# A change to a kernel

A Trainium2 kernel in raw Bass. Each change is traced through the code before it is run; then its result is given, and at the end why.

## The inputs

From the reference program:

~~~python
kernel_name = 'mk_hybrid_d2_jaxref_r8_12bae8'
~~~

The reference program's inputs, by name, type and shape:

~~~text
L0_attn_a_x: float32 [2, 512, 512]
L0_attn_a_w_q: float32 [512, 512]
L0_attn_a_w_k: float32 [512, 512]
L0_attn_a_w_v: float32 [512, 512]
L0_attn_a_w_o: float32 [512, 512]
L0_attn_b_W_in: float32 [2048, 512]
L0_attn_b_conv_w: float32 [1024, 4]
L0_attn_b_conv_b: float32 [1024]
L0_attn_b_W_x: float32 [64, 1024]
L0_attn_b_W_dt: float32 [1024, 32]
L0_attn_b_b_dt: float32 [1024]
L0_attn_b_A_log: float32 [1024, 16]
L0_attn_b_D: float32 [1024]
L0_attn_b_W_out: float32 [512, 1024]
L0_ffn_w_gate: float32 [1376, 512]
L0_ffn_b_gate: float32 [1376]
L0_ffn_w_up: float32 [1376, 512]
L0_ffn_b_up: float32 [1376]
L0_ffn_w_down: float32 [512, 1376]
L0_ffn_b_down: float32 [512]
L1_attn_a_wq: float32 [4096, 512]
L1_attn_a_wk: float32 [1024, 512]
L1_attn_a_wv: float32 [1024, 512]
L1_attn_a_wo: float32 [512, 4096]
L1_attn_b_w_gate: float32 [1376, 512]
L1_attn_b_w_up: float32 [1376, 512]
L1_attn_b_w_down: float32 [512, 1376]
L1_ffn_route_w: float32 [8, 512]
L1_ffn_A: float32 [8, 16, 512]
L1_ffn_Bw: float32 [8, 512, 16]
~~~

## The kernel

This version passes the check below. Parts that the changes do not touch are left out, as marked.

~~~python
from contextlib import ExitStack
import numpy as np
import concourse.bass as bass
from concourse import mybir
F32 = mybir.dt.float32
F32R = mybir.dt.float32r
I32 = mybir.dt.int32
BF16 = mybir.dt.bfloat16
ALU = mybir.AluOpType
ACT = mybir.ActivationFunctionType
AX = mybir.AxisListType
P = 128
B, L, H = 2, 512, 512
TT, HC = L // P, H // P
INTER = 1376
FK = -(-INTER // P)
D_IN, N_ST, R_DT, K_CONV = 1024, 16, 32, 4
DT = D_IN // P
A_HEADS, A_DK = 32, 16
G_KV, G_REP, G_HD = 8, 4, 128
GH = G_KV * G_REP
SYS, IMG = 35, 107
E, R_LORA = 8, 16
# ... lines 24 to 29 stand in the diff
LN_EPS, RMS_EPS = 1e-5, 1e-6
RING, RING_IN = 8, 4
HL = L // 2
QS = 8
def unit_names():
# ... lines 35 to 38 left out
    names += [("gv", i) for i in range(2 * HC)] + [("gk", g) for g in range(G_KV)]
    names += [(w, h) for h in range(G_KV * G_REP) for w in ("gq", "go")]
# ... lines 41 to 44 left out
def schedule():
# ... lines 46 to 56 left out
    def mix(a, c):
        out, done = [], 0
        for n, item in enumerate(a):
            out.append(item)
            want = (n + 1) * len(c) // len(a)
            out += c[done:want]
            done = want
# ... lines 64 to 75 left out
def item_units(item):
# ... lines 77 to 86 left out
        return [("mx", i) for i in range(DT)]
    if kind == "mback":
        i = item[2]
        return ([("mg", i)] if i < DT else []) + ([("mo", i - 1)] if i else [])
# ... lines 91 to 100 stand in the diff
    if kind == "topk":
        return [(w, j, c) for j in range(len(TK_W)) for w in ("tg", "tu") for c in range(HC)] + [("td", k) for k in range(FK)]
    return []
def attention_banks():
# ... lines 105 to 122 left out
CONST, CONST_W = columns([("ident", P), ("mask", P), ("key_scale", P), ("cos", L), ("sin", L), ("rev", E)])
# ... lines 124 to 133 left out
g_v g_v_kept g_k g_q g_swap g_cos g_rot g_roped g_q_high g_k_split g_q_split g_scores g_shift g_exp g_p g_turned g_pT_act g_pT_dve
g_values g_hi g_lo g_out
l_h l_read l_wh l_turned l_kept l_out
k_bits k_cand k_count k_gate k_up k_silu k_up_kept k_abs k_masked k_turned k_hi k_lo k_acc
""".split()
def added_by_row(items):
    per = dict(attn_out=TT, gqa=TT * G_KV, lora=TT, topk=TT)
    total, done = 0, {}
    for it in items:
        n = per.get(it[0], 0)
# ... lines 144 to 146 left out
        done[it[1]] = total if n else done.get(it[1], 0)
    return done
def hybrid_layers(nc, x_d, units_d, const_d, small_d, bdown_d, out_d):
# ... lines 150 to 154 left out
    for it in items:
        first_unit.append(n)
        n += len(item_units(it))
    with ExitStack() as ctx:
# ... lines 159 to 183 left out
        f_g = sb("f_g", [P, 512])
        f_s = sb("f_s", [P, 512])
# ... lines 186 to 190 left out
        def cut(stage, words, parts=1, dt=F32):
            at = cuts.get(stage, 0)
            cuts[stage] = at + words
            base, size = areas["rows" if stage in ("n", "l") else "stages"]
            assert cuts[stage] <= size, (stage, cuts[stage])
            t = nc.alloc_sbuf_tensor_at(f"{stage}_{at}", [P, words * 4 // mybir.dt.size(dt)], dt, offset=base + 4 * at, align_bytes=4)
            return t[:, :] if parts == 1 else t[:, :].rearrange("p (a c) -> p a c", a=parts)
# ... lines 198 to 218 left out
        m_pad = cut("m_front", 2 * 516, 2)
        m_acc = cut("m_front", 1024, 2)
        m_ssmT = cut("m", 512)
        m_ssm, m_sq = cut("m_front", TT * 64, TT), cut("m_front", TT * 64, TT)
# ... lines 223 to 229 stand in the diff
        g_s0 = cut("g", P)
        g_pr = cut("g", TT * (TT + 1) // 2 * P)
        g_p = [g_pr[:, t * (t + 1) // 2 * P:(t + 1) * (t + 2) // 2 * P] for t in range(TT)]
        g_bank = [(0, 0), (0, P), (1, 0), (2, 0)]
        g_out_bank = [3, 7, 6, 3]
        a_bank = attention_banks()
        g_pT = cut("g", TT * L, TT)
        g_a_hi, g_a_lo = cut("g", G_REP * L, G_REP, F32R), cut("g", G_REP * L, G_REP, F32R)
        g_max, g_sh, g_sum, g_inv = cut("g", TT), cut("g", TT), cut("g", TT), cut("g", TT)
        k_s, k_u, k_abs = cut("k", TT * INTER, TT), cut("k", TT * INTER, TT), cut("k", TT * INTER, TT)
        k_eq = cut("k", INTER)
        k_junk = cut("k", INTER, 2, BF16)
        k_sign = k_eq[:, :].bitcast(BF16)
# ... lines 243 to 249 stand in the diff
        l_eq, l_rank, l_hot = cut("l", TT * E, TT), cut("l", TT * E, TT), cut("l", TT * E, TT)
        l_max, l_first = cut("l", TT), cut("l", TT)
        ps = ctx.enter_context(nc.psum_tensor("ps", [P, 8, 512], F32))
        def col(name, lo=0, hi=None):
            a, b = (CONST if name in CONST else SMALL)[name]
            t = const if name in CONST else small
            return t[:, a + lo:(a + hi if hi is not None else b)]
        def across(ap, n):
            return ap.unsqueeze(ap.ndim).broadcast_to(list(ap.shape) + [n])
        ident = col("ident")
        stack_d = nc.dram_tensor("stack_scratch", (B, 2, 4, A_HEADS, A_DK, L), F32, kind="Internal").ap()
        bc_d = nc.dram_tensor("bc_scratch", (B, 2 * N_ST, L), F32, kind="Internal").ap()
        def counting(eng, step=None):
            made, seen, uses = {}, {}, {}
            def did(ins, sem=None):
                sem = step if sem is None else sem
                ins.then_inc(sem, 1)
                made[sem.name] = made.get(sem.name, 0) + 1
                eng.wait_ge(sem, made[sem.name])
            def go(ins, sem=None):
                sem = step if sem is None else sem
                ins.then_inc(sem, 1)
                made[sem.name] = made.get(sem.name, 0) + 1
            def own(sem, back):
                if made.get(sem.name, 0) > back:
                    eng.wait_ge(sem, made[sem.name] - back)
            def need(sem, k=1):
                seen[sem.name] = seen.get(sem.name, 0) + k
                eng.wait_ge(sem, seen[sem.name])
            def reuse(name, sem, depth=1, step=1):
                uses[name] = uses.get(name, 0) + 1
                if uses[name] > depth:
                    eng.wait_ge(sem, step * (uses[name] - depth))
# ... lines 283 to 288 left out
            return dict(did=did, go=go, own=own, need=need, reuse=reuse, f_reuse=f_reuse, skip_f=skip_f)
        block = ctx.enter_context(nc.Block())
        @block.sync
        def _(sp):
# ... lines 293 to 310 left out
            for n, it in enumerate(items):
                nxt = first_unit[n] + len(item_units(it))
                b = it[1]
                if it[0] == "attn_qkv":
                    load_units(first_unit[n] + 2 * HC)
                    for qk in range(2):
                        for m in range(HC):
                            for part, sem, src in ((0, s["a_hi"], a_hi), (1, s["a_lo"], a_lo)):
                                c["need"](sem)
                                for r in range(2):
                                    slot = 2 * part + r if qk == 0 else 2 * r + part
# ... lines 322 to 373 left out
                    c["did"](nc.gpsimd.tensor_scalar(w_hi[:, r], raw, 1.0, 1.0, ALU.mult, ALU.mult), s["unit_hi"])
                    c["did"](nc.gpsimd.tensor_tensor(w_lo[:, r], raw, w_hi[:, r].bitcast(F32), ALU.subtract), s["unit_split"])
# ... lines 376 to 387 left out
                        c["did"](nc.gpsimd.tensor_tensor(m_u[:, slot:slot + 2], m_dtx[:, i % 2].unsqueeze(1).broadcast_to([P, 2, HL]),
                                                      m_bc[:, st:st + 2], ALU.mult), s["m_u"])
# ... lines 390 to 397 left out
                        c["did"](nc.gpsimd.tensor_tensor(sw, sw, col("sin"), ALU.mult), s["g_rot"])
# ... lines 399 to 402 left out
                            c["did"](nc.gpsimd.tensor_tensor(g_q_lo[:, r], g_qk[:, r], g_q_hi[:, r].bitcast(F32), ALU.subtract), s["g_q_split"])
# ... lines 404 to 408 left out
        def _(pe):
            c = counting(pe)
            need = c["need"]
            T = nc.tensor
            drains, drained = {}, {}
            at = {"u": 0, "owed": 0, "stacks": [0, 0, 0], "maxima": [0, 0]}
            def claim(bank, sem):
                if bank in drained:
                    pe.wait_ge(*drained[bank])
                drains[sem.name] = drains.get(sem.name, 0) + 1
                drained[bank] = (sem, drains[sem.name])
                return ps[:, bank]
            def mm(out, lhsT, rhs, start, stop, sem=None):
                ins = T.matmul(out, lhsT, rhs, start=start, stop=stop)
                if sem is not None:
                    ins.then_inc(sem, 1)
                elif at["owed"]:
                    ins.then_inc(s["unit_used"], at["owed"])
                    at["owed"] = 0
            def mm3(out, lhi, llo, rhi, rlo, start, stop, sem=None):
                mm(out, llo, rhi, start, False)
                mm(out, lhi, rlo, False, False)
                mm(out, lhi, rhi, False, stop, sem)
            def turn(out, in_, sem=None):
                ins = T.transpose(out, in_, ident)
                if sem is not None:
                    ins.then_inc(sem, 1)
# ... lines 436 to 443 left out
            def project(bank_ap, name, b, sem):
                hi, lo = unit(name)
                for k in range(HC):
                    w = slice(k * P, (k + 1) * P)
                    mm3(bank_ap, hi[:, w], lo[:, w], hT_hi[:, b, k], hT_lo[:, b, k], k == 0, k == HC - 1,
                        sem if k == HC - 1 else None)
                release()
            def rows(bank_ap, names, src_hi, src_lo, t, width, sem):
                for k in range(HC):
                    hi, lo = unit(names[k], k)
                    w = slice(t * P, (t + 1) * P)
                    mm3(bank_ap[:, 0:width], src_hi[:, k, w], src_lo[:, k, w], hi[:, 0:width], lo[:, 0:width],
                        k == 0, k == HC - 1, sem if k == HC - 1 else None)
            def turn_tiles(src, turned, drain):
                for k in range(HC):
                    o = claim(k, drain)
# ... lines 460 to 465 left out
            def attn_qkv(b):
                for w in ("aq", "ak"):
                    for m in range(HC):
                        project(claim(4 + m % 2, s["a_lo"]), (w, m), b, s["a_proj"])
                for t in range(TT):
                    rows(claim(t, s["a_v_kept"]), [("av", k) for k in range(HC)], hT_hi[:, b], hT_lo[:, b], t, H, s["a_v"])
                release(HC)
                need(s["a_v_kept"], TT)
            def attn_heads(b):
                if b == 0:
                    need(s["a_ones"], 2 * TT + 1)
                for g in range(-A_LEAD, A_HEADS + 2):
                    for r in range(TT):
                        n = g + A_LEAD
                        w = slice(r * P, (r + 1) * P)
                        if n < A_HEADS:
# ... lines 482 to 485 left out
                            mm(claim(a_bank[n, r], s["a_max"]), a_q[0:64, slot, w], a_k[0:64, slot], True, True, s["a_scores"])
                        if r == 1 and turns_maxima(g):
                            j = (g + 1) // 2
                            need(s["a_max_split"])
                            turn(claim(a_bank["maxima", j], s["a_max_rows"])[0:16, 0:P], a_max_hl[:, j % 2].bitcast(F32), s["a_max_turned"])
                        if 0 <= g < A_HEADS:
# ... lines 492 to 494 left out
                            bank = 2 + r // 2 * 2
                            if r % 2 == 0:
                                if bank + 1 in drained:
                                    pe.wait_ge(*drained[bank + 1])
                                claim(bank, s["a_exp"])
                                drained[bank + 1] = drained[bank]
                            mm(ps[:, bank + r % 2], a_k[0:66, g % 6, w], a_q[0:66, g % 6], True, True, s["a_scores_T"] if r % 2 else None)
                        if 0 < g <= A_HEADS:
                            head = g - 1
                            bank, rows_at = 6 + head // 4 % 2, head % 4 * A_VW
                            if r % 2 == 0:
                                need(s["a_exp"])
                            if (head % 4, r) == (0, 0):
                                claim(bank, s["a_quad_kept"])
                            ins = T.matmul(ps[rows_at:rows_at + A_VW, bank], a_v[:, r, head * A_VW:(head + 1) * A_VW],
                                           a_pT[:, head % 2, r * L:(r + 1) * L], start=r == 0, stop=r == TT - 1,
                                           tile_position=(0, rows_at))
                            if r == TT - 1:
                                ins.then_inc(s["a_values"], 1)
                        if g % 4 == 1 and g > 4 and r == 2:
                            o = claim(6 + (g - 5) // 4 % 2, s["a_normed"])
                            for t in range(TT):
                                turn(o[:, t * P:(t + 1) * P], a_quad[:, t * P:(t + 1) * P], s["a_quad_turned"] if t == TT - 1 else None)
            def attn_out(b):
# ... lines 519 to 521 left out
                for t in range(TT):
                    rows(claim(4 + t % 2, s["x_added"]), [("ao", k) for k in range(HC)], a_oT_hi, a_oT_lo, t, H, s["a_out"])
                release(HC)
            def down(name, k, last, split, acc, kp=P):
                need(split)
                hi, lo = unit(name)
                for t in range(TT):
                    if k == 0:
                        claim(t, s["x_added"])
                    w = slice(t * P, (t + 1) * P)
                    mm3(ps[:, t], f_hi[0:kp, k % 2, w], f_lo[0:kp, k % 2, w], hi[0:kp], lo[0:kp], k == 0, k == last,
                        acc if k == last else None)
                release()
            def fproj(b, k):
                project(claim(4, s["f_gated"]), ("fg", k), b, s["f_gate"])
                project(claim(5, s["f_mul"]), ("fu", k), b, s["f_up"])
            def fdown(b, k):
                down(("fd", k), k, FK - 1, s["f_split"], s["f_acc"])
            def mfront(b):
                for i in range(DT):
                    project(claim(4 + i % 2, s["m_pad"]), ("mx", i), b, s["m_proj"])
                need(s["m_silu"], DT)
                claim(6, s["m_ssm_kept"])
                for t in range(TT):
                    for i in range(DT):
                        mm(ps[:, 6, t * 64:(t + 1) * 64], m_xs[:, i, t * P:(t + 1) * P], col("W_x", i * 64, (i + 1) * 64),
                           i == 0, i == DT - 1, s["m_ssm"] if (t, i) == (TT - 1, DT - 1) else None)
                need(s["m_rows"])
                o = claim(7, s["m_rows_kept"])
# ... lines 551 to 553 left out
            def scan(b, half, i, q):
                def time_step(i):
                    mm(claim(6, s["m_dt_clip"])[:, 0:HL], col("W_dt", i * P, (i + 1) * P)[0:R_DT],
# ... lines 557 to 559 left out
                if q == 0:
                    if i + 1 < DT:
                        time_step(i + 1)
                    claim(7, s["m_y_kept"])
# ... lines 564 to 567 left out
            def mback(b, i):
                if i < DT:
                    project(claim(4 + i % 2, s["f_gated"]), ("mg", i), b, s["f_gate"])
                    drains[s["f_mul"].name] += 1
                if i:
                    down(("mo", i - 1), i - 1, DT - 1, s["f_split"], s["f_acc"])
            def gqa(b):
                for half in range(2):
# ... lines 576 to 584 stand in the diff
                    need(s["g_q_split"])
                    if h % G_REP == 0:
                        need(s["g_k_split"])
                    drains["g_exp"] = drains.get("g_exp", 0) + 1
                    for t in range(TT):
                        bank, at_s = g_bank[t]
                        if t:
                            o = claim(bank, s["g_exp"]) if t > 1 else ps[:, bank]
                        else:
                            o = claim(bank, s["g_exp"])
# ... lines 595 to 602 left out
                def turns(h, t):
                    need(s["g_p"])
                    o = claim(4 + t % 2, s["g_pT_act"] if t else s["g_pT_dve"])
                    for kt in range(t + 1):
                        turn(o[:, kt * P:(kt + 1) * P], g_p[t][:, kt * P:(kt + 1) * P], s["g_turned"] if kt == t else None)
                def values(h):
                    need(s["g_pT_act"], TT - 1)
                    need(s["g_pT_dve"])
                    o = claim(6, s["g_lo"])
                    for kt in range(TT):
                        mm(o[:, kt * P:], g_v[:, kt, h // G_REP * P:(h // G_REP + 1) * P], g_pT[:, kt, kt * P:],
                           kt == 0, kt == TT - 1, s["g_values"] if kt == TT - 1 else None)
                def out_rows(g, tiles):
                    if 0 in tiles:
                        need(s["g_lo"], G_REP)
                    for t in tiles:
                        o = claim(g_out_bank[t], s["x_added"])
                        for r in range(G_REP):
                            hi, lo = unit(("go", g * G_REP + r), r)
                            w = slice(t * P, (t + 1) * P)
                            mm3(o, g_a_hi[:, r, w], g_a_lo[:, r, w], hi, lo, r == 0, r == G_REP - 1,
                                s["g_out"] if r == G_REP - 1 else None)
                    if TT - 1 in tiles:
                        release(G_REP)
                scores(0)
# ... lines 628 to 639 stand in the diff
                        scores(h + 1)
                    if h % G_REP == 0 and h:
                        out_rows(h // G_REP - 1, range(TT - 1))
                values(GH - 1)
                out_rows(G_KV - 1, range(TT))
            def lora(b):
                for t in range(TT):
                    o = claim(4 + t // 2, s["l_read"]) if t % 2 == 0 else ps[:, 4 + t // 2]
# ... lines 648 to 652 left out
                o = claim(6, s["l_kept"])
# ... lines 654 to 656 left out
                for t in range(TT):
                    mm(claim(t, s["x_added"]), l_whT[:, t * P:(t + 1) * P], col("Bw"), True, True, s["l_out"])
            def topk(b):
                for j, w in enumerate(TK_W):
                    for kind, sem, drain, bank in (("tg", s["k_gate"], s["k_silu"], 0), ("tu", s["k_up"], s["k_up_kept"], 4)):
                        for t in range(TT):
                            rows(claim(bank + t, drain), [(kind, j, k) for k in range(HC)], hT_hi[:, b], hT_lo[:, b], t, w, sem)
                        release(HC)
                need(s["k_masked"], TT)
                for k in range(FK + 1):
                    if k < FK:
                        kp = min(P, INTER - k * P)
                        o = claim(4 + k % 2, s["k_lo"])
                        for t in range(TT):
                            turn(o[0:kp, t * P:(t + 1) * P], k_s[:, t, k * P:k * P + kp], s["k_turned"] if t == TT - 1 else None)
                    if k:
                        down(("td", k - 1), k - 1, FK - 1, s["k_lo"], s["k_acc"], min(P, INTER - (k - 1) * P))
# ... lines 674 to 682 left out
        def _(act):
            c = counting(act, s["act_step"])
            did, go, need, reuse = c["did"], c["go"], c["need"], c["reuse"]
            A = nc.scalar.activation
            heads_done = {"a": 0, "g": 0, "swap": 0, "counts": 0}
# ... lines 688 to 721 left out
            def fmul(b, k):
                need(s["f_gate"])
                reuse("f_g", s["f_mul"])
                did(A(f_g[:, :], ps[:, 4], ACT.Silu, bias=col("b_gate", k, k + 1)), s["f_gated"])
# ... lines 726 to 739 left out
            def scan(b, half, i, q):
                def time_step(i):
                    need(s["m_dt_pre"])
                    reuse("m_e", s["m_dt_sub"])
                    bias = col("b_dt", i, i + 1)
# ... lines 745 to 756 left out
            def mback(b, i):
                if i < DT:
                    need(s["f_gate"])
                    reuse("f_g", s["f_mul"])
                    did(A(f_g[:, :], ps[:, 4 + i % 2], ACT.Silu), s["f_gated"])
            def gqa(b):
                for half in range(2):
# ... lines 764 to 771 stand in the diff
                    did(A(sw[0:64, :], ps[64:128, bank], ACT.Copy), s["g_swap"])
                    did(A(sw[64:128, :], ps[0:64, bank], ACT.Copy), s["g_swap"])
                def exp(t):
                    bank, at_s = g_bank[t]
                    if t % 2 == 0:
                        need(s["g_shift"])
                    if heads_done["g"]:
                        act.wait_ge(s["g_turned"], heads_done["g"] * TT)
                    did(A(g_p[t], g_s0 if t == 0 else ps[:, bank, at_s:at_s + (t + 1) * P], ACT.Exp, bias=g_sh[:, t:t + 1],
                          scale=G_HD ** -0.5, accum_out=g_sum[:, t:t + 1]), s["g_exp"])
                def keep_turned(t):
                    act.wait_ge(s["g_turned"], heads_done["g"] * TT + t + 1)
                    if heads_done["g"]:
                        act.wait_ge(s["g_values"], heads_done["g"])
                    did(A(g_pT[:, 0:t + 1, t * P:(t + 1) * P], ps[:, 4 + t % 2, 0:(t + 1) * P].rearrange("p (a c) -> p a c", c=P),
                          ACT.Copy), s["g_pT_act"])
                def keep_values(h):
                    need(s["g_values"])
# ... lines 790 to 809 stand in the diff
                need(s["l_turned"])
                did(A(l_whT, ps[:, 6], ACT.Copy), s["l_kept"])
            def topk(b):
                lo = 0
                for w in TK_W:
                    for t in range(TT):
                        need(s["k_gate"])
                        did(A(k_s[:, t, lo:lo + w], ps[:, t, 0:w], ACT.Silu), s["k_silu"])
# ... lines 818 to 829 stand in the diff
                    need(s["k_turned"])
                    c["f_reuse"]()
                    did(A(f_hi[0:kp, k % 2], ps[0:kp, 4 + k % 2], ACT.Copy), s["k_hi"])
            stages = dict(ln=ln, attn_qkv=attn_qkv, attn_heads=attn_heads, attn_out=attn_out, fmul=fmul, mfront=mfront,
# ... lines 834 to 836 left out
            did(A(negA[:, :], col("A_log"), ACT.Exp), s["negA_exp"])
# ... lines 838 to 841 left out
                if it[0] in stages:
                    stages[it[0]](*it[1:])
        @block.vector
        def _(dve):
# ... lines 846 to 852 stand in the diff
                did(V.tensor_tensor(lo, src, hi.bitcast(F32), ALU.subtract), sem)
            def add_rows(b, t, bank):
                did(V.tensor_tensor(x[:, b, t], x[:, b, t], ps[:, bank], ALU.add), s["x_added"])
            def ln(b):
# ... lines 857 to 861 left out
                for t in range(TT):
                    did(V.tensor_scalar(xn[:, t], x[:, b, t], mv[:, t, 0:1], sd[:, t:t + 1], ALU.subtract, ALU.mult), s["ln_rows"])
# ... lines 864 to 876 left out
            def attn_heads(b):
                if b == 0:
                    did(V.memset(a_k[64:66, :, :].bitcast(F32), 1.0), s["a_ones"])
                for g in range(-A_LEAD, A_HEADS + 3):
                    n = g + A_LEAD
                    for r in range(TT):
                        if n < A_HEADS:
# ... lines 884 to 887 left out
                            go(V.reduce_max(a_max[:, n // 2 % 2, k:k + 1], ps[:, a_bank[n, r]], AX.X), s["a_max"])
# ... lines 889 to 893 left out
                        if r == 0 and g > 4 and g % 4 == 2:
# ... lines 895 to 898 left out
                            did(V.tensor_tensor(a_o[:, :, 64 * quad:64 * quad + 64].rearrange("p t (h d) -> p t h d", h=4), o[:, :, :, 0:A_DK],
                                                across(a_inv.rearrange("p (t h) -> p t h", t=TT), A_DK), ALU.mult), s["a_normed"])
                    if n < A_HEADS and n % 2 == 1:
# ... lines 902 to 904 left out
                        did(V.tensor_scalar(hl[:, 0:8], top, -1.0, None, ALU.mult))
                        did(V.scalar_tensor_tensor(hl[:, 8:16], top, -1.0, hl[:, 0:8].bitcast(F32), ALU.mult, ALU.subtract), s["a_max_split"])
# ... lines 907 to 917 left out
            def fmul(b, k):
                if k == 0:
                    for t in range(TT):
                        did(V.tensor_tensor(x[:, b, t], x[:, b, t], bdown[:, :], ALU.add))
                need(s["f_gated"])
                need(s["f_up"])
                did(V.scalar_tensor_tensor(f_s[:, :], ps[:, 5], col("b_up", k, k + 1), f_g[:, :], ALU.add, ALU.mult), s["f_mul"])
                c["f_reuse"]()
                split(f_hi[:, k % 2], f_lo[:, k % 2], f_s[:, :], s["f_split"])
# ... lines 927 to 929 left out
            def mfront(b):
                did(V.memset(m_pad[:, :, 0:K_CONV - 1], 0.0), s["m_pad_zero"])
                for i in range(DT):
# ... lines 933 to 936 left out
                    w = [col("conv_w", i * K_CONV + j, i * K_CONV + j + 1) for j in range(K_CONV)]
                    did(V.tensor_scalar(acc, m_pad[:, i % 2, 0:L], w[0], col("conv_b", i, i + 1), ALU.mult, ALU.add))
                    for j in range(1, K_CONV):
                        did(V.scalar_tensor_tensor(acc, m_pad[:, i % 2, j:j + L], w[j], acc, ALU.mult, ALU.add),
# ... lines 941 to 943 left out
                did(V.tensor_tensor(m_sq, m_ssm, m_ssm, ALU.mult))
                parts = ((0, R_DT), (R_DT, R_DT + N_ST), (R_DT + N_ST, R_DT + 2 * N_ST))
                for k, (lo, hi) in enumerate(parts):
                    ms = m_rms[:, k * TT:(k + 1) * TT]
                    did(V.reduce_sum(ms, m_sq[:, :, lo:hi], AX.X))
                    did(V.tensor_scalar(ms, ms, 1.0 / (hi - lo), None, ALU.mult), s["m_rms_in"] if k == 2 else None)
                need(s["m_rms_sqrt"])
                did(V.reciprocal(m_rms, m_rms))
                for k, (lo, hi) in enumerate(parts):
                    did(V.tensor_tensor(m_ssm[:, :, lo:hi], m_ssm[:, :, lo:hi], across(m_rms[:, k * TT:(k + 1) * TT], hi - lo),
                                        ALU.mult), s["m_rows"] if k == 2 else None)
            def scan(b, half, i, q):
                tokens = slice(half * HL, (half + 1) * HL)
                def time_step_1(i):
                    need(s["m_dt_exp"])
                    go(V.tensor_scalar(m_dt[:, i % 2], ps[:, 6, 0:HL], col("b_dt", i, i + 1), 0.0, ALU.add, ALU.max), s["m_dt_clip"])
                    did(V.tensor_scalar(m_v, m_e, 1.0, 1.0, ALU.add, ALU.subtract))
                    did(V.tensor_tensor(m_v, m_v, m_e, ALU.subtract))
                def time_step_2(i):
# ... lines 963 to 965 left out
                    did(V.tensor_tensor(dt, dt, m_v, ALU.add))
                    did(V.tensor_tensor(m_dtx[:, i % 2], dt, m_xs[:, i, tokens], ALU.mult), s["m_dtx"])
                def skip():
# ... lines 969 to 971 left out
                    did(V.scalar_tensor_tensor(y, y, col("D", pi, pi + 1), ps[:, 7, 0:HL], ALU.mult, ALU.add))
                    did(V.tensor_tensor(y, y, ps[:, 7, HL:L], ALU.add), s["m_y_kept"])
                def times_c(st):
# ... lines 975 to 977 left out
                    if half == 0:
                        at = i * N_ST + st
                        go(V.tensor_copy(m_last[:, at:at + 2].unsqueeze(2), m_h[:, slot:slot + 2, HL - 1:HL]))
                    go(V.tensor_tensor(m_hc[:, slot:slot + 2], m_h[:, slot:slot + 2], m_bc[:, N_ST + st:N_ST + st + 2], ALU.mult), s["m_hc"])
# ... lines 982 to 984 left out
                for st in range(q * QS, (q + 1) * QS, 2):
# ... lines 986 to 988 left out
                    for r in range(2):
                        need(s["m_dA"])
                        at = i * N_ST + st + r
                        go(V.tensor_tensor_scan(m_h[:, slot + r], m_dA[:, slot + r], m_u[:, slot + r],
                                                m_last[:, at:at + 1] if half else 0.0, ALU.mult, ALU.add), s["m_h"])
# ... lines 994 to 1004 left out
                if q == N_ST // QS - 1:
                    held.append((i, tokens))
                    if (half, i) == (1, DT - 1):
                        skip()
            def mback(b, i):
                if i < DT:
                    need(s["f_gated"])
                    did(V.tensor_tensor(f_s[:, :], m_xs[:, i], f_g[:, :], ALU.mult), s["f_mul"])
                    c["f_reuse"]()
                    split(f_hi[:, i % 2], f_lo[:, i % 2], f_s[:, :], s["f_split"])
# ... lines 1015 to 1028 stand in the diff
                    go(V.tensor_scalar(g_kk[:, 0:SYS], g_kk[:, 0:SYS], 0.5, None, ALU.mult))
                    did(V.tensor_scalar(g_kk[:, SYS:IMG], g_kk[:, SYS:IMG], 1.5, None, ALU.mult))
# ... lines 1031 to 1037 stand in the diff
                    return V.reduce_max(g_max[:, t:t + 1], ps[:, bank, at_s:at_s + (t + 1) * P] if src is None else src, AX.X)
                def shifts(t):
                    pair = slice(t, t + 2)
                    did(V.tensor_scalar(g_sh[:, pair], g_max[:, pair], -G_HD ** -0.5, None, ALU.mult), s["g_shift"])
                def norms(t):
                    need(s["g_exp"], 2)
                    did(V.reciprocal(g_inv[:, t:t + 2], g_sum[:, t:t + 2]))
                    go(V.tensor_scalar(g_p[t], g_p[t], g_inv[:, t:t + 1], None, ALU.mult), s["g_p"])
                    go(V.tensor_scalar(g_p[t + 1], g_p[t + 1], g_inv[:, t + 1:t + 2], None, ALU.mult), s["g_p"])
                def keep_turned(t):
                    dve.wait_ge(s["g_turned"], done["g"] * TT + t + 1)
                    if done["g"]:
                        dve.wait_ge(s["g_values"], done["g"])
                    did(V.tensor_copy(g_pT[:, 0:t + 1, t * P:(t + 1) * P],
                                      ps[:, 4 + t % 2, 0:(t + 1) * P].rearrange("p (a c) -> p a c", c=P)), s["g_pT_dve"])
                def values_low(h):
                    need(s["g_hi"])
                    did(V.tensor_tensor(g_a_lo[:, h % G_REP], ps[:, 6], g_a_hi[:, h % G_REP].bitcast(F32), ALU.subtract), s["g_lo"])
# ... lines 1056 to 1064 stand in the diff
                    go(top(1))
                    did(V.tensor_tensor(g_s0, ps[:, 0, 0:P], col("key_scale"), ALU.mult))
                    did(V.tensor_tensor(g_s0, g_s0, col("mask"), ALU.add))
                    did(top(0, g_s0))
                    shifts(0)
                    if adds:
                        add(0)
                    need(s["g_scores"])
                    go(top(2))
# ... lines 1074 to 1079 stand in the diff
                    norms(2)
# ... lines 1081 to 1093 stand in the diff
                    add(t)
            def lora(b):
                need(s["l_h"], 2)
                for r in range(2):
# ... lines 1098 to 1101 left out
                did(V.tensor_tensor(l_rank, l_eq, col("rev").unsqueeze(1).broadcast_to([P, TT, E]), ALU.mult))
                did(V.reduce_max(l_first, l_rank, AX.X))
                did(V.tensor_tensor(l_hot, l_rank, across(l_first, E), ALU.is_equal))
                did(V.tensor_tensor(l_hot, l_hot, across(l_max, E), ALU.mult))
                for t in range(TT):
                    did(V.tensor_tensor(l_wh[:, t].rearrange("p (e r) -> p e r", e=E), l_h[:, t, 0:er].rearrange("p (e r) -> p e r", e=E),
                                        across(l_hot[:, t], R_LORA), ALU.mult), s["l_wh"] if t == TT - 1 else None)
                for t in range(TT):
                    need(s["l_out"])
                    add_rows(b, t, t)
            def topk(b):
                lo = 0
# ... lines 1114 to 1142 stand in the diff
                    did(V.tensor_scalar(k_junk[:, 0], k_abs[:, t], th, None, ALU.is_le, ALU.add, accum_out=k_cnt[:, t:t + 1]))
                    did(V.tensor_scalar(up, k_cnt[:, t:t + 1], TOPK - 0.5, None, ALU.is_lt))
                    did(V.tensor_scalar(k_low, k_t[:, t:t + 1], 0xFFFF, None, ALU.bitwise_and))
                    did(V.tensor_scalar(k_high, k_t[:, t:t + 1], 16, None, ALU.logical_shift_right))
                    did(V.tensor_tensor(k_low, k_low, up, ALU.add))
                    did(V.tensor_scalar(up, k_low, 16, None, ALU.logical_shift_right))
                    did(V.tensor_tensor(k_high, k_high, up, ALU.add))
                    did(V.tensor_scalar(k_low, k_low, 0xFFFF, None, ALU.bitwise_and))
                    did(V.tensor_scalar(k_high, k_high, 16, None, ALU.logical_shift_left))
                    did(V.tensor_tensor(k_t[:, t:t + 1], k_high, k_low, ALU.bitwise_or))
                for t in range(TT):
                    th = thr[:, t:t + 1]
# ... lines 1155 to 1161 stand in the diff
                    did(V.tensor_tensor(k_s[:, t], k_u[:, t], k_eq, ALU.mult), s["k_masked"])
                for k in range(FK):
                    kp = min(P, INTER - k * P)
                    need(s["k_hi"])
# ... lines 1166 to 1177 left out
            did(V.tensor_copy(mask_r[:, :], col("mask")))
            split(ra_hi[:, :], ra_lo[:, :], col("route_A"), None)
            dve.wait_ge(s["negA_exp"], 1)
            did(V.tensor_scalar(negA[:, :], negA[:, :], -1.0, None, ALU.mult), s["consts_ready"])
# ... lines 1182 to 1184 left out
def unit_block(name, w):
    def out_tile(m, rows):
        part = np.zeros((P, H), np.float32)
        part[:rows.shape[0]] = rows
        return part.T.reshape(HC, P, P).transpose(1, 0, 2).reshape(P, HC * P)
    def in_rows(cols):
        part = np.zeros((P, 512), np.float32)
        part[:cols.shape[1], :cols.shape[0]] = cols.T
        return part
    kind, k = name[0], name[1]
    r = slice(k * P, (k + 1) * P)
    if kind in ("aq", "ak", "fg", "fu", "mx", "gq", "gk"):
        src = w[dict(aq="L0_attn_a_w_q", ak="L0_attn_a_w_k", fg="L0_ffn_w_gate", fu="L0_ffn_w_up", mx="L0_attn_b_W_in",
                     gq="L1_attn_a_wq", gk="L1_attn_a_wk")[kind]]
# ... lines 1199 to 1201 left out
    if kind in ("av", "ao", "fd", "mo", "go", "td"):
        src = w[dict(av="L0_attn_a_w_v", ao="L0_attn_a_w_o", fd="L0_ffn_w_down", mo="L0_attn_b_W_out", go="L1_attn_a_wo",
# ... lines 1204 to 1211 left out
def constants():
# ... lines 1213 to 1222 left out
    put("cos", np.cos(ang))
# ... lines 1224 to 1265 left out
~~~

## The check

Each version is built for the chip and then run in the instruction-level simulator with its race detector on. The run must end, and the outputs must be finite and agree with the reference within bounds. A version can fail by a data race, a semaphore race, a deadlock, NaN or inf, wrong values, a read of memory that it has not written, or a refusal by the build. The simulator fills memory that was never written with NaN and refuses most reads of bytes that still belong to an earlier tile.

## Change 1, to the kernel above

~~~diff
--- before.py
+++ after.py
@@ -24,6 +24,7 @@
 EW = E * R_LORA + E
 A_LEAD = 3
 A_VW = 32
+BITS = 5
 ARENA = 19300
 TOPK = INTER // 2
 TK_W = [512, 512, INTER - 1024]
@@ -91,10 +92,10 @@
     if kind == "gqa":
         out = [("gv", i) for i in range(2 * HC)] + [("gk", 0), ("gq", 0), ("gq", 1)]
         for h in range(GH):
+            if h + 2 < GH:
+                out.append(("gq", h + 2))
             if (h + 2) % G_REP == 0 and h + 2 < GH:
                 out.append(("gk", (h + 2) // G_REP))
-            if h + 2 < GH:
-                out.append(("gq", h + 2))
             if h % G_REP == 0 and h:
                 out += [("go", h - G_REP + r) for r in range(G_REP)]
         return out + [("go", GH - G_REP + r) for r in range(G_REP)]
@@ -223,7 +224,7 @@
         m_rms = cut("m_front", 3 * TT)
         g_v = cut("g", TT * 1024, TT)
         g_sw, g_qk, g_kk = cut("g", 1024, 2), cut("g", 1024, 2), cut("g", 512)
-        g_t1 = f_g[:, :]
+        g_kc, g_qc = f_s[:, :], f_g[:, :]
         g_k0_hi, g_k0_lo = cut("g", 2 * P, 2, F32R), cut("g", 2 * P, 2, F32R)
         g_k_hi, g_k_lo = f_hi, f_lo
         g_q_hi, g_q_lo = cut("g", 1024, 2, F32R), cut("g", 1024, 2, F32R)
@@ -243,7 +244,7 @@
         k_sum, k_low, k_high = cut("k", 2), cut("k", 1, 1, I32), cut("k", 1, 1, I32)
         k_cnt, k_drop = cut("k", TT), cut("k", TT)
         k_t, k_cand, k_ok = cut("k", TT, 1, I32), cut("k", TT, 1, I32), cut("k", TT, 1, I32)
-        k_bit = cut("k", 1, 1, I32)
+        k_bit = cut("k", BITS, 1, I32)
         l_h = cut("l", TT * EW, TT)
         l_wh = cut("l", TT * P, TT)
         l_whT = cut("l", L)
@@ -576,9 +577,14 @@
                     for t in range(TT):
                         rows(claim(t, s["g_v_kept"]), [("gv", half * HC + k) for k in range(HC)], hT_hi[:, b], hT_lo[:, b], t, 512, s["g_v"])
                     release(HC)
-                project(claim(3, s["g_cos"]), ("gk", 0), b, s["g_k"])
-                project(claim(7, s["g_cos"]), ("gq", 0), b, s["g_q"])
-                project(claim(7, s["g_cos"]), ("gq", 1), b, s["g_q"])
+                def claim_rope(bank):
+                    o = claim(bank, s["g_swap"])
+                    drains["g_swap"] += 1
+                    drained[bank] = (s["g_swap"], drains["g_swap"])
+                    return o
+                project(claim_rope(3), ("gk", 0), b, s["g_k"])
+                project(claim_rope(7), ("gq", 0), b, s["g_q"])
+                project(claim_rope(7), ("gq", 1), b, s["g_q"])
                 need(s["g_v_kept"], 2 * TT)
                 def scores(h):
                     g = h // G_REP % 2
@@ -628,12 +634,12 @@
                 for h in range(GH):
                     if h % G_REP == 1 and h > 1:
                         out_rows(h // G_REP - 1, [TT - 1])
-                    if (h + 2) % G_REP == 0 and h + 2 < GH:
-                        project(claim(3, s["g_cos"]), ("gk", (h + 2) // G_REP), b, s["g_k"])
-                    if h + 2 < GH:
-                        project(claim(7, s["g_cos"]), ("gq", h + 2), b, s["g_q"])
                     if h:
                         values(h - 1)
+                    if h + 2 < GH:
+                        project(claim_rope(7), ("gq", h + 2), b, s["g_q"])
+                    if (h + 2) % G_REP == 0 and h + 2 < GH:
+                        project(claim_rope(3), ("gk", (h + 2) // G_REP), b, s["g_k"])
                     for t in range(TT):
                         turns(h, t)
                     if h + 1 < GH:
@@ -764,8 +770,8 @@
                     for t in range(TT):
                         need(s["g_v"])
                         did(A(g_v[:, t, half * 512:(half + 1) * 512], ps[:, t], ACT.Copy), s["g_v_kept"])
-                def swap(bank, sem):
-                    need(sem)
+                def swap(bank):
+                    need(s["g_cos"])
                     reuse("g_sw", s["g_roped"], 2)
                     sw = g_sw[:, heads_done["swap"] % 2]
                     heads_done["swap"] += 1
@@ -790,20 +796,23 @@
                     if h % G_REP == 0:
                         reuse("g_a_hi", s["g_out"], 1, TT)
                     did(A(g_a_hi[:, h % G_REP], ps[:, 6], ACT.Copy), s["g_hi"])
-                swap(3, s["g_k"])
-                swap(7, s["g_q"])
-                swap(7, s["g_q"])
+                swap(3)
+                swap(7)
+                swap(7)
                 for h in range(GH):
-                    for t in range(TT):
-                        exp(t)
-                    if (h + 2) % G_REP == 0 and h + 2 < GH:
-                        swap(3, s["g_k"])
-                    if h + 2 < GH:
-                        swap(7, s["g_q"])
+                    exp(0)
+                    exp(1)
                     if h:
                         keep_values(h - 1)
-                    for t in range(1, TT):
-                        keep_turned(t)
+                    exp(2)
+                    exp(3)
+                    keep_turned(1)
+                    if h + 2 < GH:
+                        swap(7)
+                    if (h + 2) % G_REP == 0 and h + 2 < GH:
+                        swap(3)
+                    keep_turned(2)
+                    keep_turned(3)
                     heads_done["g"] += 1
                 keep_values(GH - 1)
             def lora(b):
@@ -818,12 +827,16 @@
                         did(A(k_abs[:, t, lo:lo + w], k_s[:, t, lo:lo + w], ACT.Abs), s["k_abs"])
                     lo += w
                 first = heads_done["counts"]
-                with act.Fori(0, 31) as bit:
-                    act.wait_ge(s["k_cand"], bit + (first // 2 + 1))
+                def one_bit(counts, cands):
+                    act.wait_ge(s["k_cand"], cands + 1)
                     for r in range(2):
                         A(k_sign[:, r * INTER:(r + 1) * INTER], k_abs[:, 2 + r], ACT.Sign, bias=k_cand.bitcast(F32)[:, 2 + r:3 + r], scale=-1.0,
                           accum_out=k_sum[:, r:r + 1]).then_inc(s["k_count"], 1)
-                        act.wait_ge(s["k_count"], bit * 2 + (first + r + 1))
+                    act.wait_ge(s["k_count"], counts + 2)
+                one_bit(first, first // 2)
+                with act.Fori(0, 30 // BITS) as r:
+                    for j in range(BITS):
+                        one_bit(r * (2 * BITS) + (first + 2 + 2 * j), r * BITS + (first // 2 + 1 + j))
                 heads_done["counts"] += 62
                 for k in range(FK):
                     kp = min(P, INTER - k * P)
@@ -846,7 +859,7 @@
             c = counting(dve, s["dve_step"])
             did, go, need, reuse = c["did"], c["go"], c["need"], c["reuse"]
             V = nc.vector
-            done = {"a": 0, "g": 0, "bits": 0, "swap": 0}
+            done = {"a": 0, "g": 0, "bits": 0, "cands": 0, "swap": 0}
             own, held = c["own"], []
             def split(hi, lo, src, sem):
                 did(V.tensor_copy(hi, src))
@@ -1015,14 +1028,15 @@
                 else:
                     add_accumulators(b, s["f_acc"])
             def gqa(b):
-                def rope(out, bank):
-                    need(s["g_swap"], 2)
-                    did(V.tensor_tensor(g_t1, ps[:, bank], col("cos"), ALU.mult), s["g_cos"])
+                def times_cos(out, bank, sem):
+                    need(sem)
+                    did(V.tensor_tensor(out, ps[:, bank], col("cos"), ALU.mult), s["g_cos"])
+                def rope(out, part):
                     need(s["g_rot"])
-                    did(V.tensor_tensor(out, g_t1, g_sw[:, done["swap"] % 2], ALU.add), s["g_roped"])
+                    did(V.tensor_tensor(out, part, g_sw[:, done["swap"] % 2], ALU.add), s["g_roped"])
                     done["swap"] += 1
                 def rope_k(g):
-                    rope(g_kk, 3)
+                    rope(g_kk, g_kc)
                     k0, g = g_kk[:, 0:P], g % 2
                     did(V.tensor_copy(g_k0_hi[:, g], k0))
                     did(V.tensor_tensor(g_k0_lo[:, g], k0, g_k0_hi[:, g].bitcast(F32), ALU.subtract))
@@ -1031,7 +1045,7 @@
                     split(g_k_hi[:, g], g_k_lo[:, g], g_kk, s["g_k_split"])
                 def rope_q(h):
                     reuse("g_qk", s["g_q_split"], 2)
-                    rope(g_qk[:, h % 2], 7)
+                    rope(g_qk[:, h % 2], g_qc)
                     did(V.tensor_copy(g_q_hi[:, h % 2], g_qk[:, h % 2]), s["g_q_high"])
                 def top(t, src=None):
                     bank, at_s = g_bank[t]
@@ -1056,9 +1070,11 @@
                 def add(t):
                     need(s["g_out"])
                     add_rows(b, t, g_out_bank[t])
+                times_cos(g_kc, 3, s["g_k"])
+                times_cos(g_qc, 7, s["g_q"])
                 rope_k(0)
                 rope_q(0)
-                rope_q(1)
+                times_cos(g_qc, 7, s["g_q"])
                 for h in range(GH):
                     adds = h % G_REP == 1 and h > 1
                     need(s["g_scores"])
@@ -1074,6 +1090,8 @@
                     need(s["g_scores"])
                     did(top(3))
                     shifts(2)
+                    if h + 1 < GH:
+                        rope_q(h + 1)
                     norms(0)
                     if adds:
                         add(1)
@@ -1081,13 +1099,15 @@
                     if adds:
                         add(2)
                         add(3)
+                    if (h + 1) % G_REP == 0 and h + 1 < GH:
+                        rope_k((h + 1) // G_REP)
                     if h:
                         values_low(h - 1)
+                    if h + 2 < GH:
+                        times_cos(g_qc, 7, s["g_q"])
+                    if (h + 2) % G_REP == 0 and h + 2 < GH:
+                        times_cos(g_kc, 3, s["g_k"])
                     keep_turned(0)
-                    if (h + 2) % G_REP == 0 and h + 2 < GH:
-                        rope_k((h + 2) // G_REP)
-                    if h + 2 < GH:
-                        rope_q(h + 2)
                     done["g"] += 1
                 values_low(GH - 1)
                 for t in range(TT):
@@ -1114,29 +1134,39 @@
                 for w in TK_W:
                     for t in range(TT):
                         need(s["k_up"])
-                        did(V.tensor_copy(k_u[:, t, lo:lo + w], ps[:, 4 + t, 0:w]), s["k_up_kept"])
+                        need(s["k_silu"])
+                        did(V.tensor_tensor(k_u[:, t, lo:lo + w], ps[:, 4 + t, 0:w], k_s[:, t, lo:lo + w], ALU.mult), s["k_up_kept"])
                     lo += w
                 need(s["k_abs"], TT * len(TK_W))
                 did(V.memset(k_t, 0))
-                did(V.memset(k_bit, 1 << 30))
-                base, base_count = done["bits"], done["bits"] // 4
-                per = 8
-                with dve.Fori(0, 31) as bit:
-                    def step(ins, k):
-                        ins.then_inc(s["k_bits"], 1)
-                        dve.wait_ge(s["k_bits"], bit * per + (base + k + 1))
-                    V.tensor_scalar(k_cand[:, 2:4], k_t[:, 2:4], k_bit, None, ALU.bitwise_or).then_inc(s["k_cand"], 1)
-                    step(V.tensor_scalar(k_cand[:, 0:2], k_t[:, 0:2], k_bit, None, ALU.bitwise_or), 0)
+                for j in range(BITS):
+                    go(V.memset(k_bit[:, j:j + 1], 1 << 30 - j))
+                did(V.memset(k_ok, 0))
+                cands, steps, counts = done["cands"], done["bits"], 2 * done["cands"]
+                def one_bit(j, cands, steps, counts):
+                    V.tensor_scalar(k_cand, k_t, k_bit[:, j:j + 1], None, ALU.bitwise_or).then_inc(s["k_cand"], 1)
+                    dve.wait_ge(s["k_cand"], cands + 1)
                     for t in range(2):
-                        step(V.tensor_scalar(k_junk[:, t], k_abs[:, t], k_cand.bitcast(F32)[:, t:t + 1], None, ALU.is_lt, ALU.add,
-                                             accum_out=k_cnt[:, t:t + 1]), 1 + t)
-                    step(V.tensor_scalar(k_ok[:, 0:2], k_cnt[:, 0:2], TOPK - 0.5, -1.0, ALU.is_lt, ALU.mult), 3)
-                    step(V.scalar_tensor_tensor(k_t[:, 0:2], k_ok[:, 0:2], k_bit, k_t[:, 0:2], ALU.bitwise_and, ALU.bitwise_or), 4)
-                    dve.wait_ge(s["k_count"], bit * 2 + (base_count + 2))
-                    step(V.tensor_scalar(k_ok[:, 2:4], k_sum, 2.0 * TOPK - INTER - 0.5, -1.0, ALU.is_lt, ALU.mult), 5)
-                    step(V.scalar_tensor_tensor(k_t[:, 2:4], k_ok[:, 2:4], k_bit, k_t[:, 2:4], ALU.bitwise_and, ALU.bitwise_or), 6)
-                    step(V.tensor_scalar(k_bit, k_bit, 1, None, ALU.logical_shift_right), 7)
-                done["bits"] += 31 * per
+                        V.tensor_scalar(k_junk[:, t], k_abs[:, t], k_cand.bitcast(F32)[:, t:t + 1], None, ALU.is_lt, ALU.add,
+                                        accum_out=k_cnt[:, t:t + 1]).then_inc(s["k_bits"], 1)
+                    dve.wait_ge(s["k_bits"], steps + 2)
+                    V.tensor_scalar(k_ok[:, 0:2], k_cnt[:, 0:2], TOPK - 0.5, -1.0, ALU.is_lt, ALU.mult).then_inc(s["k_bits"], 1)
+                    dve.wait_ge(s["k_count"], counts + 2)
+                    V.tensor_scalar(k_ok[:, 2:4], k_sum, 2.0 * TOPK - INTER - 0.5, -1.0, ALU.is_lt, ALU.mult).then_inc(s["k_bits"], 1)
+                    dve.wait_ge(s["k_bits"], steps + 4)
+                    V.scalar_tensor_tensor(k_t, k_ok, k_bit[:, j:j + 1], k_t, ALU.bitwise_and, ALU.bitwise_or).then_inc(s["k_bits"], 1)
+                    dve.wait_ge(s["k_bits"], steps + 5)
+                def next_bits(shift, steps):
+                    V.tensor_scalar(k_bit, k_bit, shift, None, ALU.logical_shift_right).then_inc(s["k_bits"], 1)
+                    dve.wait_ge(s["k_bits"], steps + 1)
+                one_bit(0, cands, steps, counts)
+                next_bits(1, steps + 5)
+                with dve.Fori(0, 30 // BITS) as r:
+                    for j in range(BITS):
+                        one_bit(j, r * BITS + (cands + 1 + j), r * (5 * BITS + 1) + (steps + 6 + 5 * j), r * (2 * BITS) + (counts + 2 + 2 * j))
+                    next_bits(BITS, r * (5 * BITS + 1) + (steps + 6 + 5 * BITS))
+                done["cands"] += 31
+                done["bits"] += 6 + 30 // BITS * (5 * BITS + 1)
                 thr = k_t.bitcast(F32)
                 for t in range(2, TT):
                     th, up = thr[:, t:t + 1], k_ok[:, t:t + 1]
@@ -1155,7 +1185,6 @@
                     did(V.tensor_scalar(k_junk[:, 0], k_abs[:, t], th, None, ALU.is_lt, ALU.add, accum_out=k_cnt[:, t:t + 1]))
                     did(V.tensor_scalar(k_drop[:, t:t + 1], k_cnt[:, t:t + 1], -1.0, TOPK + 0.5, ALU.mult, ALU.add))
                     did(V.tensor_scalar(k_eq, k_abs[:, t], th, None, ALU.is_equal))
-                    did(V.tensor_tensor(k_u[:, t], k_u[:, t], k_s[:, t], ALU.mult))
                     did(V.tensor_tensor_scan(k_s[:, t], k_eq, k_eq, 0.0, ALU.add, ALU.max))
                     did(V.scalar_tensor_tensor(k_eq, k_s[:, t], k_drop[:, t:t + 1], k_eq, ALU.is_gt, ALU.mult))
                     did(V.scalar_tensor_tensor(k_eq, k_abs[:, t], th, k_eq, ALU.is_gt, ALU.add))
~~~

### Trace

1. The diff in order.
 - `BITS = 5` is a new constant.
 - `item_units("gqa")`: ("gq", h+2) now precedes ("gk", ...).
 - `g_t1` becomes `g_kc` = f_s and `g_qc` = f_g.
 - `k_bit` grows from 1 to 5 words.
 - PE: `claim_rope` on banks 3 and 7, drained by `g_swap` in place of `g_cos`. In the loop, `values(h-1)` precedes the projections, and q precedes k.
 - ACT `swap`: waits `g_cos`. The gqa loop order becomes exp 0, 1, keep_values, exp 2, 3, keep_turned(1), swaps, keep_turned(2), (3).
 - ACT topk: `one_bit`, one bit ahead of a Fori of 6 rounds by 5.
 - DVE: `cands` added; rope split into `times_cos` and `rope`; `rope_q(h+1)` and `rope_k` moved.
 - DVE topk: `k_u` is the product with `k_s` at evacuation; bit loop rewritten; the late product removed.

2. Space for "k". 3·4·1376 = 16512, k_eq 1376 gives 17888, k_junk 1376 gives 19264, k_sum/k_low/k_high 4 gives 19268, k_cnt/k_drop 8 gives 19276, k_t/k_cand/k_ok 12 gives 19288, k_bit 5 gives 19293 words (77172 bytes). ARENA is 19300 words (77200 bytes). If the unprinted `areas` entry is ARENA, it fits with 7 words over.

3. Unit order. PE after the change takes ("gq", h+2) and then ("gk", (h+2)//4). The list has the same order, and ("go") of group h//4-1 still follows. The tail tile at h%4==1 uses units that are held, released at `TT - 1 in tiles`. Consistent.

4. `claim_rope` counts. `claim` adds one to drains["g_swap"], the next line adds another, and `swap` increments `g_swap` twice. k0 → 2, q0 → 4, q1 → 6. The second claim of bank 7 waits for 4. ACT order is 3, 7, 7, then 7 and 3; PE order is the same. Does DVE finish reading the bank before PE rewrites it? `swap` begins with `need(s["g_cos"])`, so `g_swap` follows the cos product. DVE's `times_cos` order is k0, q0, q1, then q, k, matching ACT. Closed.

5. g_kc and g_qc. g_qc is written by `times_cos` for q(h+2) at DVE trip h, after `rope_q(h+1)` read it in the same trip behind a `did`. g_kc is written at h=2 and read by `rope_k(1)` at h=3, next written at h=6. All on DVE with waits. Closed.

6. g_sw slots. Swap order is k0 q0 q1 q2 q3 q4 k1 q5. Rope order on DVE: k0, q0, then q1 (h=0), q2 (h=1), q3 (h=2), q4 and k1 (h=3), q5 (h=4). The same sequence, so parity agrees. The seventh swap (k1, ACT trip 2) waits g_roped ≥ 5, which is rope_q(3) in DVE trip 2. The GpSimd order of rotations and splits is partly left out; it is not relied on.

7. Topk counts. One `one_bit` gives k_bits +5 (2 counts, 2 ok, 1 k_t). First bit 5, shift 1, then rounds of 26: 6 + 6·26 = 162 = 31·5 + 7. Round r=1, j=2 is bit 8: cands 5+1+2 = 8, counts 10+2+4 = 16 = 2·8, steps 26+6+10 = 42. Before bit 8 there are 8·5 + 2 shifts = 42. Agrees. Last bit: r=5, j=4, cands 30, counts 60. ACT: `r*10 + first+2+2j` gives the same 60. Bit values: 30; then 29..25, and >>5 each round, down to 4..0. Agrees.

8. Topk data. `k_u` reads PSUM bank 4+t and `k_s` behind `need(k_up)` and `need(k_silu)`. Twelve Silu increments meet twelve needs. One PSUM operand and one SBUF operand on DVE, which the Trainium skill's PSUM page permits. The scan overwrites k_s only after the product exists and after `need(s["k_abs"], TT * len(TK_W))`. The two k_junk writes go to different halves. k_sum is rewritten by ACT only after the next k_cand, which follows DVE's k_ok. Closed.

9. The moved `keep_values`. Does ACT waiting there, before exp(2), lean on something behind exp(2)? Trip h=4 first.
 - PE h=4: values(3) does `claim(6, s["g_lo"])`. Then projections, turns, scores(5), and `if h % G_REP == 0 and h: out_rows(h // G_REP - 1, range(TT - 1))`. Tiles 0, 1, 2 take g_out_bank 3, 7, 6, each with `claim(..., s["x_added"])`. So drained[6] = (x_added, X+3), where X is the count before.
 - PE h=5: out_rows(0, [3]) claims bank 3 and waits x_added ≥ X+1. Then values(4): `o = claim(6, s["g_lo"])` waits x_added ≥ X+3.
 
 In trips 1 to 4, no x_added claim sits between consecutive values claims on bank 6.

10. Who gives X+3? DVE `add(2)`, in the head loop only where `adds = h % G_REP == 1 and h > 1`, first at h=5. Order of DVE h=5: tops 1, 0, shifts(0), add(0), tops 2, 3, shifts(2), rope_q(6), norms(0), add(1), `norms(2)`, then `if adds: add(2); add(3)`. `norms(2)` begins with `need(s["g_exp"], 2)`. Heads 0 to 4 gave 20; norms(0) needs 22, norms(2) needs 24. So both exp(2) and exp(3) of head 5 must be complete.

11. ACT h=5: exp(0), exp(1) bring g_exp to 22. Next `if h: keep_values(h - 1)` is keep_values(4), whose `need(s["g_values"])` has been met 4 times (heads 0 to 3) and now asks for 5. The fifth comes from PE values(4), held in step 9 at x_added ≥ X+3. exp(2) stands behind it on the same queue.
 The ring: ACT waits for values(4); PE waits for add(2); DVE waits for exp(3); exp(3) is behind ACT's wait. Could add(1) or add(0) satisfy PE? They give X+1 and X+2 only. Could another x_added come earlier? Every x_added inside gqa comes from `add`, in DVE order. The ring closes on every schedule.

12. Was that ring open before? The old ACT loop ran exp(t) for all four t before `keep_values`, so g_exp reached 24 without values(4). Removing that order makes the ring.

13. Weighing. The rope handshake, buffers and topk counts hold on the printed lines. The hang at head 5 of the first gqa item comes before any topk of that batch and does not depend on timing. The forecast is a deadlock among ACT, PE and DVE.

Verdict before the run: it deadlocks (chance of passing: 3 in 100).

### Result

The version deadlocked.

~~~text
DeadlockException: Deadlock detected!
simulate(): machine quiescent with 11 timeline(s) still parked — deadlock:
  Core 0: DVE waits for ACT, ACT waits for PE, PE waits for DVE.
  The program has branches, so an instruction said to be still to come may never run.
  Core 0: DVE is stuck at I-29342 (Reciprocal, kernel.py:1058): g_exp (Sem197) is 22 and must be >= 24. ACT I-21169 (Activation, kernel.py:786) would add 1, but comes 3 instructions after I-21164, where ACT is stuck; 233 more instructions would add to it.
  Core 0: ACT is stuck at I-21164 (EventSemaphore, just before kernel.py:798): g_values (Sem202) is 4 and must be >= 5. PE I-11461 (Matmult, kernel.py:423) would add 1, but comes 4 instructions after I-11457, where PE is stuck; 59 more instructions would add to it.
  Core 0: PE is stuck at I-11457 (EventSemaphore, just before kernel.py:423): x_added (Sem117) is 34 and must be >= 35. DVE I-29347 (TensorTensor, kernel.py:868) would add 1, but comes 3 instructions after I-29342, where DVE is stuck; 85 more instructions w
~~~

## Trying a fix

Steps 9 to 11 found this ring: DVE has `g_exp` 22 of 24 in `norms(2)`, ACT has `g_values` 4 of 5 in `keep_values(4)`, PE has `x_added` 34 of 35, so X is 32. The repair puts `add(2)` ahead of `norms(2)`, keeping the moved `keep_values`.

~~~diff
--- before.py
+++ after.py
@@ -1096,7 +1096,7 @@
                     if adds:
                         add(1)
+                        add(2)
                     norms(2)
                     if adds:
-                        add(2)
                         add(3)
                     if (h + 1) % G_REP == 0 and h + 1 < GH:
~~~

`add(2)` then needs only the third `g_out`, which PE issues at the end of trip 4. `x_added` reaches 35, `values(4)` runs and ACT reaches exp(2). The same holds for heads 9 to 29. The order of the adds and every count stay as they were, so no claim changes. The open risk is what the hang hid: topk's rewritten bit loop and the rope's reuse of f_s and f_g, which the trace found consistent on printed lines. Chance of passing: 88 in 100.

The patched version passed the check.

The pass confirms that `add(2)` ahead of `norms(2)` opens the ring, and that topk and the rope's buffers hold in the simulator; the patched version was not run on a chip. The patch cures the fault and keeps the moved `keep_values`. It gives up a little freedom: `norms(2)` now also stands behind the third `g_out`. Putting `keep_values` back behind exp(3) would mend it too, but undoes that part of the change.

## Why change 1 failed

The rule comes from the code: each engine meets its waits in queue order, so a wait may be moved ahead of work only if nothing that must come before the awaited increment, through waits or through queue order on any engine, needs that work. The old ACT order ran all four exps before `keep_values` and so protected the claim of bank 6 in `values`. A chip would hang too, since the Trainium skill's page on debugging hangs names unsatisfiable semaphore waits as a cause; not run on one.

The trace in hindsight. The forecast of a deadlock was right. Steps 9 to 11 decided it, and step 12 rightly names the old ACT order as the protection. Step 2 rested on the left-out `areas` entry; the build went through, so the space was accepted. Step 6 left the GpSimd order open; the patched version, which differs from the failing one only in the place of `add(2)`, settles it for the simulator, along with the rope handshake and the topk counts.

To carry over. When a wait is moved ahead of work on one engine, follow every wait that the awaited increment depends on, a PSUM bank claim among them, to the instruction that satisfies it. Check whether that instruction, or anything ahead of it in its own queue, needs the work now queued behind the moved wait. Here `add(2)` did not need the exps itself, but `norms(2)` ahead of it did.
